# A change to a kernel

A Trainium2 kernel in Tile for eight cores. Each change is traced through the code before it is run; then its result is given, and at the end why.

## The inputs

From the reference program:

~~~python
kernel_name = 'mk_macaron_d1_jaxref_r4_230e6f'
~~~

The reference program's inputs, by name, type and shape, before any split over the cores:

~~~text
L0_attn_X: bfloat16 [1, 4096, 256]
L0_attn_Wq: bfloat16 [256, 256]
L0_attn_Wk: bfloat16 [256, 256]
L0_attn_Wv: bfloat16 [256, 256]
L0_attn_Wo: bfloat16 [256, 256]
L0_attn_We: bfloat16 [32, 256]
L0_ffn_w_gate: bfloat16 [704, 256]
L0_ffn_w_up: bfloat16 [704, 256]
L0_ffn_w_down: bfloat16 [256, 704]
~~~

## The kernel

This version passes the check below.

~~~python
import math
import concourse.bass as bass
from concourse import mybir
F32 = mybir.dt.float32
BF = mybir.dt.bfloat16
I32 = mybir.dt.int32
I16 = mybir.dt.int16
OP = mybir.AluOpType
AF = mybir.ActivationFunctionType
AX = mybir.AxisListType
ALL = ("core_a", "core_b", "hbm")
GROUPS = [list(range(8))]
D = 256
INNER = 704
BLK = 16
NT = 4
SHARD = INNER // 8
HALF = INNER // 2
DEPTH = 64
SHIFT_ROW = 48
OCT = 128.0 / math.log(2.0)
SHIFT = 70.0
DVE_EVERY = 6
def input_shard_spec():
    return {
        "L0_attn_X": (None, ALL, None),
        "L0_attn_Wq": (ALL, None),
        "L0_attn_Wk": (ALL, None),
        "L0_attn_Wv": (ALL, None),
        "L0_ffn_w_gate": (ALL, None),
        "L0_ffn_w_up": (ALL, None),
        "L0_ffn_w_down": (ALL, None),
    }
def kernel(tc, ins, outs):
    nc = tc.nc
    x_in = ins["L0_attn_X"]
    out = outs[0]
    from contextlib import ExitStack
    with ExitStack() as ctx:
        const = ctx.enter_context(tc.tile_pool(name="const", bufs=1))
        big = ctx.enter_context(tc.tile_pool(name="big", bufs=1))
        work = ctx.enter_context(tc.tile_pool(name="work", bufs=4))
        small = ctx.enter_context(tc.tile_pool(name="small", bufs=8))
        ppool = ctx.enter_context(tc.tile_pool(name="ppool", bufs=16))
        ps_sc = ctx.enter_context(tc.tile_pool(name="ps_sc", bufs=1, space=bass.MemoryType.PSUM))
        ps_pv = ctx.enter_context(tc.tile_pool(name="ps_pv", bufs=1, space=bass.MemoryType.PSUM))
        ps_mi = ctx.enter_context(tc.tile_pool(name="ps_mi", bufs=1, space=bass.MemoryType.PSUM))
        def bc(ap, n):
            return ap.unsqueeze(2).to_broadcast([ap.shape[0], ap.shape[1], n])
        xraw = const.tile([128, NT, D], BF, name="xraw")
        xv = x_in[0, :, :].rearrange("(t p) d -> p t d", p=128)
        wraw = const.tile([128, 688], BF, name="wraw")
        nc.sync.dma_start(out=wraw[0:SHARD, 0:256], in_=ins["L0_ffn_w_gate"][:, :])
        nc.scalar.dma_start(out=wraw[0:SHARD, 256:512], in_=ins["L0_ffn_w_up"][:, :])
        nc.gpsimd.dma_start(out=xraw[:, 0, :], in_=xv[:, 0, :])
        nc.sync.dma_start(out=xraw[:, 1:NT, :], in_=xv[:, 1:NT, :])
        nc.scalar.dma_start(out=wraw[:, 512:688],
                            in_=ins["L0_ffn_w_down"][:, :].rearrange("n (q i) -> (n q) i", q=4))
        identf = const.tile([128, 128], F32, name="identf")
        nc.gpsimd.memset(identf[:], 1.0)
        nc.gpsimd.affine_select(out=identf[:], in_=identf[:], pattern=[[-1, 128]], base=0,
                                channel_multiplier=1, compare_op=OP.is_equal, fill=0.0)
        ident = const.tile([128, 128], BF, name="ident")
        nc.gpsimd.tensor_copy(ident[:], identf[:])
        nat = {}
        for nm in ("q", "k"):
            nat[nm] = const.tile([128, D], BF, name="nat" + nm)
            nc.gpsimd.memset(nat[nm][:], 0.0)
        for nm in ("q", "k"):
            w = ins["L0_attn_W" + nm]
            for h in range(2):
                nc.sync.dma_start(out=nat[nm][64 * h:64 * h + 16, :], in_=w[16 * h:16 * h + 16, :])
                nc.sync.dma_start(out=nat[nm][64 * h + 16:64 * h + 48, :], in_=ins["L0_attn_We"][:, :])
        natv = const.tile([32, D], BF, name="natv")
        nc.sync.dma_start(out=natv[:], in_=ins["L0_attn_Wv"][:, :])
        nato = const.tile([128, 2, D], BF, name="nato")
        nc.sync.dma_start(out=nato[:], in_=ins["L0_attn_Wo"][:, :].rearrange("(a p) d -> p a d", p=128))
        rowm = const.tile([1, 3, 128], F32, name="rowm")
        nc.gpsimd.memset(rowm[:], 0.0)
        for h in range(2):
            b = 64 * h
            nc.gpsimd.memset(rowm[:, 0, b:b + 16], 0.25 * OCT)
            nc.gpsimd.memset(rowm[:, 0, b + 16:b + 48], 0.1 * OCT)
            nc.gpsimd.memset(rowm[:, 1, b + SHIFT_ROW:b + SHIFT_ROW + 1], -SHIFT * OCT)
            nc.gpsimd.memset(rowm[:, 2, b + SHIFT_ROW:b + SHIFT_ROW + 2], 1.0)
        mhalf = const.tile([128, NT], F32, name="mhalf")
        nc.gpsimd.memset(mhalf[:], -0.5)
        spare = const.tile([128, 256], BF, name="spare")
        nc.gpsimd.memset(spare[:], 0.0)
        ones = const.tile([128, 1], F32, name="ones")
        nc.gpsimd.memset(ones[:], 1.0)
        one1 = const.tile([1, 1], F32, name="one1")
        nc.gpsimd.memset(one1[:], 1.0)
        clk = {"pe": 0.0, "act": 0.0, "dve": 0.0, "pool": 0.0}
        LAT = {"pe": 0.2, "act": 0.2, "dve": 0.14, "pool": 0.2}
        cur = [None]
        chains = []
        class Chain:
            def __init__(self, g, pri, t=0.0, tol=0.02):
                self.g, self.pri, self.t, self.tol = g, pri, t, tol
                self.ended = False
                self.req = None
                self.resume()
            def resume(self):
                prev, cur[0] = cur[0], self
                try:
                    self.req = next(self.g)
                except StopIteration:
                    self.ended = True
                cur[0] = prev
            def start(self):
                if self.req[0] == "ev":
                    return math.inf
                at = max(self.t, clk[self.req[0]])
                for ring in self.req[2:]:
                    at = max(at, ring.free())
                return at
        in_order = [False]
        def spawn(g, pri, tol=0.02, at=None):
            if in_order[0]:
                for _ in g:
                    pass
                return
            t = at if at is not None else (cur[0].t if cur[0] else 0.0)
            chains.append(Chain(g, pri, t, tol))
        def now():
            return cur[0].t
        def delay(x):
            cur[0].t += x
        class Ring:
            def __init__(self, n):
                self.n, self.out = n, []
            def free(self):
                k = len(self.out) - self.n
                return -1.0 if k < 0 else math.inf if self.out[k] is None else self.out[k]
            def take(self):
                self.out.append(None)
                return len(self.out) - 1
            def give(self, k):
                self.out[k] = now()
            def live(self):
                return sum(x is None for x in self.out[-self.n:])
        class Slots:
            def __init__(self):
                self.at = [-1.0] * 3
                self.beside = 0
            def free(self):
                return min(math.inf if x is None else x for x in self.at)
            def take(self, beside=False):
                i = min(range(3), key=lambda i: math.inf if self.at[i] is None else self.at[i])
                assert self.at[i] is not None
                self.at[i] = None
                self.beside += beside
                return i, ps_sc.tile([128, 2, 512], F32, name="sc", tag=f"sc{i}"), beside
            def give(self, tk):
                self.at[tk[0]] = now()
                self.beside -= tk[2]
        class Beside:
            def free(self):
                return math.inf if attending[0] and sc_ring.beside >= LIMIT else sc_ring.free()
        LIMIT = 1
        attending, heavy = [False], [0]
        sc_ring, beside = Slots(), Beside()
        pd_ring, p_ring, h_ring = Ring(6), Ring(12), Ring(5)
        mi_ring = Ring(1)
        def grab(shape, dtype, name, cost):
            yield ("pe", cost, mi_ring)
            return ps_mi.tile(shape, dtype, name=name, tag="mi"), mi_ring.take()
        marks = {}
        def mark(what):
            marks[what] = now()
        def need(what):
            yield ("ev", lambda: marks.get(what))
        def drive():
            while chains:
                chains.sort(key=lambda c: c.pri)
                for c in list(chains):
                    while not c.ended and c.req[0] == "ev":
                        t = c.req[1]()
                        if t is None:
                            break
                        c.t = max(c.t, t)
                        c.resume()
                chains[:] = [c for c in chains if not c.ended]
                if not chains:
                    return
                st = [(c.start(), c) for c in chains]
                at = min(x for x, _ in st)
                if at == math.inf:
                    raise RuntimeError("every chain waits: " + str([(c.pri, c.req) for c in chains]))
                first = next(c for x, c in st if x <= at + 1e-9)
                for x, c in st:
                    if c.req[0] == first.req[0] and x <= at + (c.tol if c.pri < first.pri - 0.05 else 0.02):
                        at, first = x, c
                        break
                e, cost = first.req[0], first.req[1]
                clk[e] = at + cost
                first.t = at + cost + LAT[e]
                first.resume()
                if first.ended:
                    chains.remove(first)
        def moments(xs, tagp):
            T = len(xs)
            st = small.tile([128, T, 6], F32, name="ln_st" + tagp)
            mv = small.tile([128, T, 2], F32, name="ln_mv" + tagp)
            r = small.tile([128, T], F32, name="ln_r" + tagp)
            for i, xa in enumerate(xs):
                yield ("dve", 0.34)
                nc.vector.bn_stats(out=st[:, i, :], in_=xa)
            yield ("dve", 0.07 * T)
            for i in range(T):
                nc.vector.bn_aggr(out=mv[:, i, :], in_=st[:, i, :])
            yield ("pool", 0.9)
            nc.gpsimd.tensor_scalar(out=r[:], in0=mv[:, :, 1], scalar1=1e-5, scalar2=None, op0=OP.add)
            nc.gpsimd.tensor_tensor(out=r[:], in0=r[:], in1=mhalf[:, 0:T], op=OP.pow)
            return mv, r
        def normalize(xa, oa, mv, r, i):
            yield ("dve", 0.33)
            nc.vector.tensor_scalar(out=oa, in0=xa, scalar1=mv[:, i, 0:1], scalar2=r[:, i:i + 1],
                                    op0=OP.subtract, op1=OP.mult)
        def layernorm(xa, oa, tagp):
            mv, r = yield from moments([xa], tagp)
            yield from normalize(xa, oa, mv, r, 0)
        def quant(src, dst, N, floor, tagp, R=128):
            nb = N // BLK
            us = N / 960.0 + 0.065
            s3 = src.rearrange("p (b k) -> p b k", k=BLK)
            am = small.tile([R, nb], F32, name="q_am" + tagp)
            inv = small.tile([R, nb], F32, name="q_inv" + tagp)
            yield ("dve", us)
            nc.vector.tensor_reduce(out=am[:], in_=s3, axis=AX.X, op=OP.max, apply_absolute_value=True)
            yield ("dve", 0.08)
            nc.vector.tensor_scalar(out=am[:], in0=am[:], scalar1=1.0 / 6.0, scalar2=floor, op0=OP.mult, op1=OP.max)
            yield ("dve", nb * 8 / 960.0)
            nc.vector.reciprocal(inv[:], am[:])
            v = work.tile([R, N], F32, name="q_v" + tagp, bufs={"h": 5, "x": 4}.get(tagp, 1))
            c = work.tile([R, N], BF, name="q_c" + tagp, bufs={"h": 5, "x": 4}.get(tagp, 1))
            v3 = v[:].rearrange("p (b k) -> p b k", k=BLK)
            yield ("dve", us)
            nc.vector.scalar_tensor_tensor(out=v3, in0=s3, scalar=1.0 - 2.0 ** -22, in1=bc(inv[:], BLK),
                                           op0=OP.mult, op1=OP.mult)
            yield ("dve", us / 2 + 0.03)
            nc.vector.tensor_scalar(out=c[:].bitcast(I16), in0=v[:].bitcast(I16).rearrange("p (n w) -> p n w", w=2)[:, :, 1],
                                    scalar1=0x7F80, scalar2=None, op0=OP.bitwise_and)
            yield ("dve", us / 4 + 0.04)
            nc.vector.tensor_scalar(out=c[:], in0=c[:], scalar1=1.0, scalar2=1.5 * 2.0 ** 22, op0=OP.max, op1=OP.mult)
            yield ("dve", us)
            nc.vector.tensor_add(v[:], v[:], c[:])
            yield ("dve", us)
            nc.vector.tensor_sub(v[:], v[:], c[:])
            yield ("dve", us)
            nc.vector.tensor_mul(dst.rearrange("p (b k) -> p b k", k=BLK), v3, bc(am[:], BLK))
        GATHER = 4.2
        def gather(dst, src, pat, kind="repeat"):
            yield ("pool", GATHER)
            with tc.collective(replica_groups=GROUPS, shared_outs=[dst], sems=1) as cc:
                (recv,) = cc.sems
                inc = cc.remote_dma_broadcast_einops(dst, src, remote_sem=recv, **{kind: pat})
                cc.wait_inc(recv, inc, acquire=[dst])
        def evac(dst, src, cost):
            if attending[0]:
                yield ("dve", cost)
                nc.vector.tensor_copy(dst, src)
            else:
                yield ("act", cost)
                nc.scalar.copy(dst, src)
        wall = const.tile([128, 8, 608], BF, name="wall")
        wq = const.tile([128, 688], BF, name="wq")
        wsend = const.tile([128, 608], BF, name="wsend")
        nc.gpsimd.memset(wsend[:, 352:608], 0.0)
        def weights_in():
            yield from quant(wraw[0:SHARD, 0:512], wq[0:SHARD, 0:512], 512, 1e-12, "wi", SHARD)
            pw, tk = yield from grab([128, 352], BF, "pw", 0.5)
            for a in range(4):
                nc.tensor.transpose(pw[:, a * SHARD:(a + 1) * SHARD], wq[0:SHARD, a * 128:(a + 1) * 128],
                                    ident[0:SHARD, 0:SHARD])
            yield from evac(wsend[:, 0:352], pw[:, 0:352], 0.36)
            mi_ring.give(tk)
            yield from gather(wall[:, :, 0:352], wsend[:, 0:352], "R p f -> S p R f")
            mark("in")
        def weights_down():
            yield from quant(wraw[:, 512:688], wq[:, 512:688], 176, 1e-12, "wd")
            pw, tk = yield from grab([128, 256], BF, "pw", 0.4)
            for a in range(2):
                nc.tensor.transpose(pw[0:SHARD, a * 128:(a + 1) * 128],
                                    wq[:, 512 + a * SHARD:512 + (a + 1) * SHARD], ident[:])
            yield ("act", 0.35)
            for a in range(2):
                nc.scalar.copy(
                    wsend[0:SHARD, 352 + a * 128:352 + (a + 1) * 128].rearrange("p (q n) -> p n q", q=4),
                    pw[0:SHARD, a * 128:(a + 1) * 128].rearrange("p (n q) -> p n q", q=4))
            mi_ring.give(tk)
            yield from gather(wall[:, :, 352:608], wsend[:, 352:608], "R p f -> S p R f")
            mark("down")
        wT = {}
        wvT = const.tile([128, 2, 32], BF, name="wvT")
        woT = const.tile([128, 2, 256], BF, name="woT")
        qscale = const.tile([128, 1], F32, name="qscale")
        qbias = const.tile([128, 1], F32, name="qbias")
        kbias = const.tile([128, 1], F32, name="kbias")
        def attn_weights():
            psr, tk = yield from grab([128, 3], F32, "psr", 1.2)
            for i in range(3):
                nc.tensor.matmul(psr[:, i:i + 1], lhsT=rowm[:, i, :], rhs=one1[:], start=True, stop=True)
            yield ("act", 0.2)
            for i, dst in enumerate((qscale, qbias, kbias)):
                nc.scalar.copy(dst[:], psr[:, i:i + 1])
            mi_ring.give(tk)
            for nm in ("q", "k"):
                p, tk = yield from grab([128, 2, 128], BF, "pwt", 0.3)
                for a in range(2):
                    nc.tensor.transpose(p[:, a, :], nat[nm][:, a * 128:(a + 1) * 128], ident[:])
                yield ("act", 0.26)
                wT[nm] = const.tile([128, 2, 128], BF, name="wT" + nm)
                nc.scalar.copy(wT[nm][:], p[:])
                mi_ring.give(tk)
            p, tk = yield from grab([128, 2, 32], BF, "pwt", 0.3)
            for a in range(2):
                nc.tensor.transpose(p[:, a, :], natv[:, a * 128:(a + 1) * 128], ident[0:32, 0:32])
            yield ("act", 0.12)
            nc.scalar.copy(wvT[:], p[:])
            mi_ring.give(tk)
            p, tk = yield from grab([128, 2, 2, 128], BF, "pwt", 0.5)
            for a in range(2):
                for b in range(2):
                    nc.tensor.transpose(p[:, a, b, :], nato[:, b, a * 128:(a + 1) * 128], ident[:])
            yield ("act", 0.5)
            nc.scalar.copy(woT[:], p[:].rearrange("p a b n -> p a (b n)"))
            mi_ring.give(tk)
            mark("attn")
        def transpose2(src_bf, name):
            pt, tk = yield from grab([128, 2, 128], BF, "pt2", 0.3)
            for a in range(2):
                nc.tensor.transpose(pt[:, a, :], src_bf[:, a * 128:(a + 1) * 128], ident[:])
            xt = work.tile([128, 2, 128], BF, name=name)
            yield from evac(xt[:], pt[:], 0.24)
            mi_ring.give(tk)
            return xt
        def quant_x(xn, tagp):
            xq = work.tile([128, D], BF, name="xq")
            yield from quant(xn, xq[:], D, 1e-12, "x")
            return (yield from transpose2(xq, "xqT"))
        hold = [False]
        def ffn(xqT, xres, dst, alone=""):
            yield from need("in")
            hT = work.tile([SHARD, 8, 128], BF, name="hT")
            ends, order = [], []
            def half(f, pri):
                yield ("ev", lambda: None if hold[0] else 0.0)
                yield ("pe", 0.8, beside, h_ring)
                tk, hk = sc_ring.take(True), h_ring.take()
                ps = tk[1]
                for gu in range(2):
                    for k in range(2):
                        nc.tensor.matmul(ps[:, gu, 0:HALF], lhsT=xqT[:, k, :],
                                         rhs=wall[:, 4 * f:4 * f + 4, (2 * gu + k) * SHARD:(2 * gu + k + 1) * SHARD],
                                         start=(k == 0), stop=(k == 1))
                th = work.tile([128, HALF], F32, name="th", bufs=5)
                yield ("act", 0.34)
                nc.scalar.activation(out=th[:], in_=ps[:, 0, 0:HALF], func=AF.Tanh, scale=0.5)
                yield ("dve", 0.43)
                nc.vector.scalar_tensor_tensor(out=th[:], in0=th[:], scalar=1.0, in1=ps[:, 0, 0:HALF],
                                               op0=OP.add, op1=OP.mult)
                yield ("dve", 0.43)
                nc.vector.tensor_mul(th[:], th[:], ps[:, 1, 0:HALF])
                sc_ring.give(tk)
                cur[0].pri = pri
                hq = work.tile([128, HALF], BF, name="hq", bufs=5)
                yield from quant(th[:], hq[:], HALF, 2e-12, "h")
                ph, mk = yield from grab([SHARD, 4, 128], BF, "ph", 0.5)
                for k in range(4):
                    nc.tensor.transpose(ph[:, k, :], hq[:, k * SHARD:(k + 1) * SHARD], ident[:])
                yield from evac(hT[:, 4 * f:4 * f + 4, :], ph[:], 0.4)
                mi_ring.give(mk)
                h_ring.give(hk)
                order.append(f)
                ends.append(now())
            for f in range(2):
                spawn(half(f, cur[0].pri + 0.01 * f - 0.02),
                      cur[0].pri + 0.01 * f - (4.0 if attending[0] or "x1" in marks else 0.02), cur[0].tol)
            yield from need("down")
            if alone:
                po = hot[alone][:, 0:D]
            else:
                yield ("ev", lambda: max(ends) if len(ends) == 2 else None)
                yield ("pe", 1.2, beside)
                tk = sc_ring.take(True)
                po = tk[1][:, 0, 0:D]
            for f in range(2):
                if alone:
                    yield ("ev", lambda f=f: ends[f] if len(ends) > f else None)
                    yield ("pe", 0.7)
                    adding[0] = f == 0
                for i in range(4):
                    k = 4 * order[f] + i
                    q, a = divmod(k, 2)
                    nc.tensor.matmul(po, lhsT=hT[:, k, :],
                                     rhs=wall[0:SHARD, :, 352 + a * 128 + q * 32:352 + a * 128 + (q + 1) * 32],
                                     start=(f == 0 and i == 0), stop=(f == 1 and i == 3))
            yield ("dve", 0.34)
            nc.vector.scalar_tensor_tensor(out=dst, in0=po, scalar=0.25, in1=xres, op0=OP.mult, op1=OP.add)
            if not alone:
                sc_ring.give(tk)
        hot, adding = {}, [False]
        def keep_warm(key, end):
            hot[key] = ps_pv.tile([128, 512], F32, name="hot" + key, tag="pv")
            while end not in marks:
                yield ("ev", lambda: None if adding[0] else 0.0)
                yield ("pe", 0.11)
                if adding[0]:
                    continue
                nc.tensor.matmul(hot[key][:, 256:512], lhsT=ident[:], rhs=spare[:], start=True, stop=True)
                delay(0.05)
        xn1 = big.tile([128, NT, D], F32, name="xn1")
        x1 = [big.tile([128, D], F32, name=f"x1_{t}") for t in range(NT)]
        KT, QT, V = {}, {}, {}
        vts = []
        for t in range(NT):
            vt = big.tile([128, 8, 2, 32], BF, name=f"V{t}")
            nc.gpsimd.memset(vt[:], 1.0)
            vts.append(vt)
        first = []
        def moments_in():
            first.extend((yield from moments([xraw[:, t, :] for t in range(NT)], "r")))
            mark("moments")
        def stage1(t):
            yield from need("moments")
            yield from normalize(xraw[:, t, :], xn1[:, t, :], *first, t)
            xqT = yield from quant_x(xn1[:, t, :], "a")
            yield from ffn(xqT, xraw[:, t, :], x1[t][:], alone="" if t else "first")
            mark("x1")
            xb = work.tile([128, D], BF, name="xb")
            yield from layernorm(x1[t][:], xb[:], "b")
            xbT = yield from transpose2(xb, "xbT")
            xall = big.tile([128, 8, 2, 128], BF, name=f"xall{t}")
            if t == 0:
                hold[0] = True
            yield from gather(xall[:].rearrange("p r a n -> p r (a n)"), xbT[:].rearrange("p a n -> p (a n)"),
                              "R p f -> S p R f")
            yield from need("attn")
            def project(nm):
                dst = big.tile([128, 2, 512], BF, name=f"{nm}T{t}")
                tk = None
                for c in range(2):
                    yield ("pe", 0.65) if c else ("pe", 0.65, beside)
                    if not c:
                        tk = sc_ring.take(True)
                        ps = tk[1]
                    for k in range(2):
                        nc.tensor.matmul(ps[:, c, :], lhsT=wT[nm][:, k, :], rhs=xall[:, 4 * c:4 * c + 4, k, :],
                                         start=(k == 0), stop=(k == 1))
                for c in range(2):
                    act = not attending[0] and c == 0
                    yield ("act", 0.57) if act else ("dve", 0.62)
                    if nm == "q" and act:
                        nc.scalar.activation(out=dst[:, c, :], in_=ps[:, c, :], func=AF.Identity, scale=qscale[:],
                                             bias=qbias[:])
                    elif nm == "q":
                        nc.vector.tensor_scalar(out=dst[:, c, :], in0=ps[:, c, :], scalar1=qscale[:], scalar2=qbias[:],
                                                op0=OP.mult, op1=OP.add)
                    elif act:
                        nc.scalar.activation(out=dst[:, c, :], in_=ps[:, c, :], func=AF.Identity, bias=kbias[:])
                    else:
                        nc.vector.tensor_scalar(out=dst[:, c, :], in0=ps[:, c, :], scalar1=kbias[:], scalar2=None,
                                                op0=OP.add)
                sc_ring.give(tk)
                (KT if nm == "k" else QT)[t] = dst
                mark((nm, t))
                if nm == "q":
                    hold[0] = False
            spawn(project("k"), cur[0].pri - 8.02, cur[0].tol)
            spawn(project("q"), cur[0].pri - 8.01, cur[0].tol)
            pv_, tk = yield from grab([128, 8, 32], F32, "pvp", 0.5)
            for r in range(8):
                for k in range(2):
                    nc.tensor.matmul(pv_[:, r, :], lhsT=xall[:, r, k, :], rhs=wvT[:, k, :],
                                     start=(k == 0), stop=(k == 1))
            yield from evac(vts[t][:, :, :, 0:16], pv_[:].rearrange("p r (h e) -> p r h e", h=2), 0.33)
            mi_ring.give(tk)
            V[t] = vts[t]
            mark(("v", t))
        recs = const.tile([128, NT, 4, 4], F32, name="recs")
        flag = const.tile([1, 1], I32, name="flag")
        LEAST, MOST = 1e-33, 1e30
        def check_sums():
            for s in range(NT):
                yield from need(("sums", s))
            yield from need("last")
            rf = recs[:].rearrange("p s i j -> p (s i j)")
            ok = small.tile([128, 16 * NT], F32, name="ok", bufs=1)
            yield ("dve", 0.13)
            nc.vector.tensor_scalar(out=ok[:], in0=rf, scalar1=LEAST, scalar2=None, op0=OP.is_ge)
            yield ("dve", 0.13)
            nc.vector.scalar_tensor_tensor(out=ok[:], in0=rf, scalar=MOST, in1=ok[:], op0=OP.is_le, op1=OP.mult)
            okc = small.tile([128, 1], F32, name="okc", bufs=1)
            yield ("dve", 0.13)
            nc.vector.tensor_reduce(out=okc[:], in_=ok[:], axis=AX.X, op=OP.min)
            oks = small.tile([128, 16], BF, name="oks", bufs=1)
            yield ("dve", 0.08)
            nc.vector.tensor_copy(oks[:], okc[:].to_broadcast([128, 16]))
            oka = small.tile([128, 8, 16], BF, name="oka", bufs=1)
            yield from gather(oka[:], oks[:], "R p f -> S p R f")
            bad = small.tile([128, 1], F32, name="bad", bufs=1)
            yield ("dve", 0.2)
            nc.vector.tensor_reduce(out=bad[:], in_=oka[:].rearrange("p r f -> p (r f)"), axis=AX.X, op=OP.min)
            yield ("dve", 0.08)
            nc.vector.tensor_scalar(out=bad[:], in0=bad[:], scalar1=-1.0, scalar2=1.0, op0=OP.mult, op1=OP.add)
            pf, tk = yield from grab([1, 1], F32, "pf", 0.3)
            nc.tensor.matmul(pf[:], lhsT=bad[:], rhs=ones[:], start=True, stop=True)
            yield ("dve", 0.08)
            nc.vector.tensor_scalar(out=flag[:], in0=pf[:], scalar1=1.0, scalar2=None, op0=OP.min)
            mi_ring.give(tk)
        def stage2(s, pvs):
            os_ = work.tile([128, 8, 32], BF, name="os")
            pt, tk = yield from grab([128, 4, 4, 32], F32, "pvt", 1.0)
            for i in range(4):
                nc.tensor.transpose(pt[:, i, :, :].rearrange("p j e -> p (j e)"), pvs[:, i * 128:(i + 1) * 128], identf[:])
            rec = recs[:, s, :, :]
            yield ("dve", 0.1)
            nc.vector.tensor_scalar(out=rec, in0=pt[:, :, :, 16], scalar1=1e-37, scalar2=None, op0=OP.max)
            yield ("dve", 0.13)
            nc.vector.reciprocal(rec, rec)
            yield ("dve", 0.56)
            for c in range(2):
                for h in range(2):
                    j = 2 * c + h
                    nc.vector.tensor_mul(os_[:, 4 * c:4 * c + 4, 16 * h:16 * h + 16], pt[:, :, j, 0:16],
                                         bc(rec[:, :, j], 16))
            mi_ring.give(tk)
            mark(("sums", s))
            oa = work.tile([128, 8, 32], BF, name="oa")
            yield from gather(oa[:], os_[:], "R p S f -> S p R f", kind="rearrange")
            oT = yield from transpose2(oa[:].rearrange("p r f -> p (r f)"), "oT")
            po, tk = yield from grab([128, D], F32, "po", 0.5)
            for k in range(2):
                nc.tensor.matmul(po[:], lhsT=oT[:, k, :], rhs=woT[:, k, :], start=(k == 0), stop=(k == 1))
            heavy[0] += 1
            x2 = work.tile([128, D], F32, name="x2", bufs=2)
            yield ("dve", 0.34)
            nc.vector.tensor_add(x2[:], po[:], x1[s][:])
            mi_ring.give(tk)
            xn = work.tile([128, D], F32, name="xn", bufs=2)
            yield from layernorm(x2[:], xn[:], "c")
            if s == NT - 1:
                mark("last")
            xqT = yield from quant_x(xn[:], "b")
            yo = work.tile([128, D], BF, name="yo")
            yield from ffn(xqT, x2[:], yo[:], alone="last" if s == NT - 1 else "")
            heavy[0] -= 1
            if s == NT - 1:
                mark("out")
            yall = work.tile([128, 8, D], BF, name="yall", bufs=1)
            yield from gather(yall[:], yo[:], "R p f -> S p R f")
            nc.sync.dma_start(
                out=out[0, :, :].rearrange("(r q p) d -> q p r d", q=NT, p=128)[s], in_=yall[:])
        pvt, count, taken = {}, {}, {0: 0.0}
        def take_pv(s):
            pvs = work.tile([128, 512], F32, name="pvs", bufs=2)
            yield ("dve", 0.6)
            nc.vector.tensor_copy(pvs[:], pvt[s][:])
            taken[s + 1] = now()
            if s == NT - 1:
                spawn(keep_warm("last", "out"), 9.0)
            spawn(stage2(s, pvs), 2.6 + 0.1 * s)
        def unit_pv(s, u, halves):
            t, r = divmod(u, 8)
            yield from need(("v", t))
            yield ("ev", lambda: taken.get(s))
            yield ("ev", lambda: max(x[1] for x in halves) if all(x[1] is not None for x in halves) else None)
            yield ("pe", 0.55)
            k = count.get(s, 0)
            count[s] = k + 1
            if k == 0:
                pvt[s] = ps_pv.tile([128, 512], F32, name="pv", tag="pv")
            for c in range(2):
                for h in range(2):
                    j = 2 * c + h
                    nc.tensor.matmul(pvt[s][32 * j:32 * j + 32, :], lhsT=V[t][:, r, h, :], rhs=halves[c][0](h),
                                     start=(k == 0), stop=(k == 31), tile_position=(0, 32 * j))
            for x in halves:
                x[2].give(x[3])
            if k == 31:
                spawn(take_pv(s), 0)
        def exp_act(sc, tk, half):
            yield ("act", 0.905, p_ring)
            half[2], half[3] = p_ring, p_ring.take()
            pt = ppool.tile([128, 2, 512], BF, name="P", bufs=12)
            nc.scalar.activation(out=pt[:], in_=sc[:], func=AF.Exp, scale=1.0 / OCT)
            sc_ring.give(tk)
            half[0] = lambda h: pt[:, h, :]
            half[1] = now()
        nd = [0]
        def exp_dve(sc, tk, half):
            yield ("dve", 1.15, pd_ring)
            half[2], half[3] = pd_ring, pd_ring.take()
            pt = ppool.tile([128, 1024], I16, name="Pd", bufs=6)
            nc.vector.tensor_scalar(out=pt[:], in0=sc[:].rearrange("p a n -> p (a n)"), scalar1=127.0 * 128.0,
                                    scalar2=0.0, op0=OP.add, op1=OP.max)
            sc_ring.give(tk)
            cur[0].pri = 2.5
            fr = ppool.tile([128, 1024], I16, name="fr", bufs=2)
            f2 = ppool.tile([128, 1024], BF, name="f2", bufs=2)
            yield ("dve", 0.34)
            nc.vector.tensor_scalar(out=fr[:], in0=pt[:], scalar1=127, scalar2=None, op0=OP.bitwise_and)
            yield ("dve", 0.34)
            nc.vector.tensor_scalar(out=f2[:], in0=fr[:], scalar1=-128.0, scalar2=0.3395 / 128.0, op0=OP.add,
                                    op1=OP.mult)
            yield ("dve", 0.6)
            nc.vector.tensor_mul(f2[:], f2[:], fr[:])
            yield ("dve", 0.6)
            nc.vector.tensor_add(pt[:], pt[:], f2[:])
            half[0] = lambda h: pt[:, h * 512:(h + 1) * 512].bitcast(BF)
            half[1] = now()
            nd[0] -= 1
        def scores():
            gap = 0
            for n in range(NT * 32):
                s, u = divmod(n, 32)
                t, r = divmod(u, 8)
                attending[0] = ("q", s) in marks and ("k", t) in marks
                yield from need(("q", s))
                yield from need(("k", t))
                attending[0] = True
                halves = [[None] * 4, [None] * 4]
                for c in range(2):
                    yield ("pe", 0.42, sc_ring)
                    tk = sc_ring.take()
                    sc = tk[1]
                    for h in range(2):
                        nc.tensor.matmul(sc[:, h, :],
                                         lhsT=KT[t][DEPTH * h:DEPTH * (h + 1), r // 4, (r % 4) * 128:(r % 4 + 1) * 128],
                                         rhs=QT[s][DEPTH * h:DEPTH * (h + 1), c, :], start=True, stop=True)
                    gap += 1
                    if gap >= (8 if heavy[0] else 4) and nd[0] < 2 and u < 29 and ("v", NT - 1) in marks:
                        gap = 0
                        nd[0] += 1
                        spawn(exp_dve(sc, tk, halves[c]), 0)
                    else:
                        spawn(exp_act(sc, tk, halves[c]), 0)
                spawn(unit_pv(s, u, halves), 1)
            attending[0] = False
        E = mybir.EngineType
        with tc.manual_schedule(engines={E.PE, E.Activation, E.DVE}):
            spawn(keep_warm("first", ("k", 0)), 9.0, 0.02, 2.0)
            spawn(weights_in(), 1.8, 0.25)
            spawn(stage1(0), 2.0, 0.25)
            spawn(moments_in(), 1.7)
            spawn(attn_weights(), 2.05)
            spawn(weights_down(), 1.95)
            for t in range(1, NT):
                spawn(stage1(t), 2.1 + 0.1 * t)
            spawn(scores(), 0)
            spawn(check_sums(), 5.0)
            drive()
        def true_max():
            for h in range(2):
                rows = slice(DEPTH * h, DEPTH * (h + 1))
                m = work.tile([128, 32], F32, name="m", bufs=2)
                for s in range(NT):
                    for r in range(8):
                        mx = small.tile([128, NT], F32, name="mx")
                        for t in range(NT):
                            tk = sc_ring.take()
                            ps = tk[1]
                            sc_ring.give(tk)
                            for c in range(2):
                                nc.tensor.matmul(ps[:, c, :], lhsT=QT[s][rows, r // 4, (r % 4) * 128:(r % 4 + 1) * 128],
                                                 rhs=KT[t][rows, c, :], start=True, stop=True)
                            nc.vector.tensor_reduce(out=mx[:, t:t + 1], in_=ps[:].rearrange("p c n -> p (c n)"),
                                                    axis=AX.X, op=OP.max)
                        nc.vector.tensor_reduce(out=m[:, s * 8 + r:s * 8 + r + 1], in_=mx[:], axis=AX.X, op=OP.max)
                nc.vector.tensor_scalar(out=m[:], in0=m[:], scalar1=-1.0, scalar2=-SHIFT * OCT, op0=OP.mult, op1=OP.add)
                for i in range(2):
                    part = work.tile([128, 32], BF, name="part", bufs=2)
                    nc.vector.tensor_copy(part[:], m[:])
                    nc.vector.tensor_sub(m[:], m[:], part[:])
                    mi_ring.take()
                    pt = ps_mi.tile([32, 128], BF, name="mT", tag="mi")
                    nc.tensor.transpose(pt[:], part[:], ident[:])
                    row = work.tile([32, 128], BF, name="row", bufs=2)
                    nc.vector.tensor_copy(row[:], pt[:])
                    at = DEPTH * h + SHIFT_ROW + i
                    for s in range(NT):
                        nc.sync.dma_start(out=QT[s][at:at + 1, :, :].rearrange("o c (r n) -> o (c r) n", n=128),
                                          in_=row[8 * s:8 * s + 8, :])
        redo = nc.values_load(flag[0:1, 0:1], min_val=0, max_val=1)
        with tc.If(redo > 0):
            in_order[0] = True
            cur[0] = Chain(iter(()), 0)
            true_max()
            pvt.clear()
            count.clear()
            for s in range(NT):
                for u in range(32):
                    t, r = divmod(u, 8)
                    halves = [[None] * 4, [None] * 4]
                    for c in range(2):
                        tk = sc_ring.take()
                        sc = tk[1]
                        for h in range(2):
                            nc.tensor.matmul(sc[:, h, :],
                                             lhsT=KT[t][DEPTH * h:DEPTH * (h + 1), r // 4, (r % 4) * 128:(r % 4 + 1) * 128],
                                             rhs=QT[s][DEPTH * h:DEPTH * (h + 1), c, :], start=True, stop=True)
                        spawn(exp_act(sc, tk, halves[c]), 0)
                    spawn(unit_pv(s, u, halves), 1)
~~~

## The check

Each version is built for the chip and then run in the instruction-level simulator with its race detector on. The run must end, and the outputs must be finite and agree with the reference within bounds. A version can fail by a data race, a semaphore race, a deadlock, NaN or inf, wrong values, a read of memory that it has not written, or a refusal by the build. The simulator fills memory that was never written with NaN and refuses most reads of bytes that still belong to an earlier tile. Tile gives a tile its slot at its first write; tiles of one tag take their slots in the order in which the code first writes them, while other ready work may be reordered; a deadlock over slots is found when the kernel is built.

## Change 1, to the kernel above

~~~diff
--- before.py
+++ after.py
@@ -439,33 +439,34 @@
                               "R p f -> S p R f")
             yield from need("attn")
             def project(nm):
-                dst = big.tile([128, 2, 512], BF, name=f"{nm}T{t}")
-                tk = None
-                for c in range(2):
-                    yield ("pe", 0.65) if c else ("pe", 0.65, beside)
-                    if not c:
-                        tk = sc_ring.take(True)
-                        ps = tk[1]
+                dst = [big.tile([128, 512], BF, name=f"{nm}T{t}{c}") for c in range(2)]
+                (KT if nm == "k" else QT)[t] = dst
+                yield ("pe", 0.6, beside)
+                tk = sc_ring.take(True)
+                ps = tk[1]
+                ends = []
+                def part(c):
+                    if c:
+                        yield ("pe", 0.6)
                     for k in range(2):
                         nc.tensor.matmul(ps[:, c, :], lhsT=wT[nm][:, k, :], rhs=xall[:, 4 * c:4 * c + 4, k, :],
                                          start=(k == 0), stop=(k == 1))
-                for c in range(2):
-                    act = not attending[0] and c == 0
+                    act = not attending[0] and nm == "k"
                     yield ("act", 0.57) if act else ("dve", 0.62)
-                    if nm == "q" and act:
-                        nc.scalar.activation(out=dst[:, c, :], in_=ps[:, c, :], func=AF.Identity, scale=qscale[:],
-                                             bias=qbias[:])
-                    elif nm == "q":
-                        nc.vector.tensor_scalar(out=dst[:, c, :], in0=ps[:, c, :], scalar1=qscale[:], scalar2=qbias[:],
+                    if nm == "q":
+                        nc.vector.tensor_scalar(out=dst[c][:], in0=ps[:, c, :], scalar1=qscale[:], scalar2=qbias[:],
                                                 op0=OP.mult, op1=OP.add)
                     elif act:
-                        nc.scalar.activation(out=dst[:, c, :], in_=ps[:, c, :], func=AF.Identity, bias=kbias[:])
+                        nc.scalar.activation(out=dst[c][:], in_=ps[:, c, :], func=AF.Identity, bias=kbias[:])
                     else:
-                        nc.vector.tensor_scalar(out=dst[:, c, :], in0=ps[:, c, :], scalar1=kbias[:], scalar2=None,
+                        nc.vector.tensor_scalar(out=dst[c][:], in0=ps[:, c, :], scalar1=kbias[:], scalar2=None,
                                                 op0=OP.add)
-                sc_ring.give(tk)
-                (KT if nm == "k" else QT)[t] = dst
-                mark((nm, t))
+                    mark((nm, t, c))
+                    ends.append(now())
+                    if len(ends) == 2:
+                        sc_ring.give(tk)
+                spawn(part(1), cur[0].pri + 0.1)
+                yield from part(0)
                 if nm == "q":
                     hold[0] = False
             spawn(project("k"), cur[0].pri - 8.02, cur[0].tol)
@@ -571,6 +572,7 @@
             k = count.get(s, 0)
             count[s] = k + 1
             if k == 0:
+                mark("pv")
                 pvt[s] = ps_pv.tile([128, 512], F32, name="pv", tag="pv")
             for c in range(2):
                 for h in range(2):
@@ -617,19 +619,20 @@
             for n in range(NT * 32):
                 s, u = divmod(n, 32)
                 t, r = divmod(u, 8)
-                attending[0] = ("q", s) in marks and ("k", t) in marks
-                yield from need(("q", s))
-                yield from need(("k", t))
+                attending[0] = ("q", s, 0) in marks and ("k", t, r // 4) in marks
+                yield from need(("k", t, r // 4))
+                yield from need(("q", s, 0))
                 attending[0] = True
                 halves = [[None] * 4, [None] * 4]
                 for c in range(2):
+                    yield from need(("q", s, c))
                     yield ("pe", 0.42, sc_ring)
                     tk = sc_ring.take()
                     sc = tk[1]
                     for h in range(2):
                         nc.tensor.matmul(sc[:, h, :],
-                                         lhsT=KT[t][DEPTH * h:DEPTH * (h + 1), r // 4, (r % 4) * 128:(r % 4 + 1) * 128],
-                                         rhs=QT[s][DEPTH * h:DEPTH * (h + 1), c, :], start=True, stop=True)
+                                         lhsT=KT[t][r // 4][DEPTH * h:DEPTH * (h + 1), (r % 4) * 128:(r % 4 + 1) * 128],
+                                         rhs=QT[s][c][DEPTH * h:DEPTH * (h + 1), :], start=True, stop=True)
                     gap += 1
                     if gap >= (8 if heavy[0] else 4) and nd[0] < 2 and u < 29 and ("v", NT - 1) in marks:
                         gap = 0
@@ -641,7 +644,7 @@
             attending[0] = False
         E = mybir.EngineType
         with tc.manual_schedule(engines={E.PE, E.Activation, E.DVE}):
-            spawn(keep_warm("first", ("k", 0)), 9.0, 0.02, 2.0)
+            spawn(keep_warm("first", "pv"), 9.0, 0.02, 2.0)
             spawn(weights_in(), 1.8, 0.25)
             spawn(stage1(0), 2.0, 0.25)
             spawn(moments_in(), 1.7)
@@ -664,8 +667,8 @@
                             ps = tk[1]
                             sc_ring.give(tk)
                             for c in range(2):
-                                nc.tensor.matmul(ps[:, c, :], lhsT=QT[s][rows, r // 4, (r % 4) * 128:(r % 4 + 1) * 128],
-                                                 rhs=KT[t][rows, c, :], start=True, stop=True)
+                                nc.tensor.matmul(ps[:, c, :], lhsT=QT[s][r // 4][rows, (r % 4) * 128:(r % 4 + 1) * 128],
+                                                 rhs=KT[t][c][rows, :], start=True, stop=True)
                             nc.vector.tensor_reduce(out=mx[:, t:t + 1], in_=ps[:].rearrange("p c n -> p (c n)"),
                                                     axis=AX.X, op=OP.max)
                         nc.vector.tensor_reduce(out=m[:, s * 8 + r:s * 8 + r + 1], in_=mx[:], axis=AX.X, op=OP.max)
@@ -681,8 +684,9 @@
                     nc.vector.tensor_copy(row[:], pt[:])
                     at = DEPTH * h + SHIFT_ROW + i
                     for s in range(NT):
-                        nc.sync.dma_start(out=QT[s][at:at + 1, :, :].rearrange("o c (r n) -> o (c r) n", n=128),
-                                          in_=row[8 * s:8 * s + 8, :])
+                        for c in range(2):
+                            nc.sync.dma_start(out=QT[s][c][at:at + 1, :].rearrange("o (r n) -> o r n", n=128),
+                                              in_=row[8 * s + 4 * c:8 * s + 4 * c + 4, :])
         redo = nc.values_load(flag[0:1, 0:1], min_val=0, max_val=1)
         with tc.If(redo > 0):
             in_order[0] = True
@@ -699,7 +703,7 @@
                         sc = tk[1]
                         for h in range(2):
                             nc.tensor.matmul(sc[:, h, :],
-                                             lhsT=KT[t][DEPTH * h:DEPTH * (h + 1), r // 4, (r % 4) * 128:(r % 4 + 1) * 128],
-                                             rhs=QT[s][DEPTH * h:DEPTH * (h + 1), c, :], start=True, stop=True)
+                                             lhsT=KT[t][r // 4][DEPTH * h:DEPTH * (h + 1), (r % 4) * 128:(r % 4 + 1) * 128],
+                                             rhs=QT[s][c][DEPTH * h:DEPTH * (h + 1), :], start=True, stop=True)
                         spawn(exp_act(sc, tk, halves[c]), 0)
                     spawn(unit_pv(s, u, halves), 1)
~~~

### Trace

1. The hunks in order.
   - `project`: `dst` changes from one [128, 2, 512] bf16 tile to two [128, 512] tiles, registered in `KT`/`QT` at once. The second half moves into a spawned `part(1)`. Marks become `(nm, t, c)`, and one `sc` slot is given back when `ends` has two entries.
   - `unit_pv`: `mark("pv")` is added at `k == 0`, next to the `pv` tile (`ps_pv`, tag `pv`, bufs=1).
   - `scores`: needs the per-half marks and uses new indices.
   - `keep_warm("first", ...)`: its end changes from `("k", 0)` to `"pv"`.
   - `true_max`, its row DMA and the redo loop: re-indexed to `[r // 4]` and `[c]`.

2. Tiles and names. For t = 0 the names are `kT00`, `kT01`, `qT00`, `qT01`, and for t = 3 `kT30` and so on, all distinct. Each tile is 1024 B per partition, so two equal the old 2048 B and space does not grow.

3. Could a reader meet an unwritten half? `KT[t] = dst` now precedes the writes. At n = 0 (s=0, t=0, r=0) `scores` needs `("k",0,0)`, `("q",0,0)`, then `("q",0,c)`. At n = 4, r // 4 = 1 and `("k",0,1)` is needed. At n = 127, s=3, t=3, r=7, `("k",3,1)`. Each mark follows the instruction that writes that half, and Tile adds the semaphore for the read-after-write. Every consumer inside the scheduled region is covered.

4. Slot bookkeeping in `project`. `sc_ring.take(True)` happens once. `part(0)` and `part(1)` write `ps[:, 0, :]` and `ps[:, 1, :]`, each 512 fp32 = 2048 B, one bank each, so the two accumulation groups (k = 0, 1) never share a zero region. The second part to finish sees `len(ends) == 2` and gives the slot. Closures over `ps`, `tk`, `ends`, `nm` belong to one `project` call. `part(1)` asks only for `pe` and then ACT or DVE, so it cannot wait on a ring held by its own owner. This is sound.

5. Operand legality. The evacuation reads PSUM fp32 and writes bf16 SBUF on ScalarE or VectorE, with [128,1] scalars; both engines may read PSUM. `rhs=QT[s][c][64h:64h+64, :]` is [64, 512] and `lhsT` is [64, 128], the same start partitions for both operands (0 or 64).

6. The redo path. `true_max` takes query block r from `QT[s][r // 4]` at columns (r % 4)*128, and keys `KT[t][c]`, which matches the old layout. The row DMA for c=1, s=3 reads `row[28:32, :]` and writes 4 × 128 elements into `QT[3][1]`; rows 24..27 go to c=0. That covers all eight blocks.

7. `keep_warm` and the `pv` tag. `hot["first"]` and `pvt[0]` share tag `pv` with bufs=1, so one slot serves both. The `pv` tile can have the slot only after the release of `hot["first"]`, and a release depends on all accessors of the tile. Question: can a `hot` matmul be issued after the first `pv` matmul?

8. The loop reads: `while end not in marks:`, then `yield ("ev", ...)`, then `yield ("pe", 0.11)`, then `if adding[0]: continue`, then the matmul into `hot[key][:, 256:512]`. The marks are tested before the two yields and not after. A chain parked on `("pe", 0.11)` therefore issues one more matmul whatever was marked meanwhile.

9. Where is the chain parked when `mark("pv")` runs? After each matmul it parks on `ev`, and the next pass of `drive` begins by resolving events: with `adding[0]` False the lambda returns 0.0 and the chain moves to `("pe", 0.11)` before any chain is picked. `unit_pv` runs its mark only when picked for its own `("pe", 0.55)`. So at the mark `keep_warm` is parked on `pe`, unless `adding[0]` is True.

10. Could `adding[0]` be True then? The "first" ffn sets it True at f = 0 and False at f = 1. K, Q and V of block 0 derive from `x1[0]`, which is written after f = 1, and the "last" ffn comes after `pv` results of s = 3. At the first `unit_pv` it is therefore False, and the `continue` is not taken.

11. Order on the TensorE queue. The `unit_pv` resume runs `mark("pv")`, allocates `pvt[0]` and emits its four matmuls without a yield. Some later pick resumes `keep_warm`: it emits one matmul into `hot["first"]` and only then sees `"pv"` in marks and ends. Nothing else removes that parked chain; `drive` continues until `chains` is empty.

12. Before the change the same extra matmul followed `mark(("k", 0))`. The `pv` tile then came later: scores, an exp of 0.905 on ACT and `need(("v", 0))` stand between, time in which the parked chain gets its pick. The new mark removes that distance completely.

13. Consequence. `manual_schedule` names `E.PE`, so PE instructions keep the emitted order: first `pv` matmul, later the last `hot` matmul. The first `pv` write waits for the slot, the slot waits for the release of `hot["first"]`, the release waits for the last `hot` matmul, and that matmul stands behind the `pv` write on the same in-order engine. This is a cycle, independent of data. The Trainium skill's TensorE page says matmuls start and complete in program order, so the engine offers no way round it.

14. Weighing. The split of K and Q, its marks and the redo indices close. The fault at the `pv` tag occurs on every schedule the cost clock can produce, since step 9 fixes the parked state. It should be met at build time as a slot deadlock. A read-back complaint about old tile bytes is a lesser possibility, since slot handover should stop first.

Verdict before the run: it deadlocks (chance of passing: 4 in 100).

### Result

The version deadlocked.

~~~text
concourse.bass_interp.DeadlockException: Deadlock detected!
Tile pv_639 (needed by I-640, InstMatmult from kernel.py::580) is waiting for a slot of tag 'pv' (without tag= or offset=, a tile's tag is its name) of pool 'ps_pv' (bufs=1); all of that tag's slots are held by hotfirst_190.
If the tiles on a line above must be live at the same time, raise bufs= for their tag or give some of them another tag.
Core 0, ins I-641, InstMatmult from kernel.py::580 deadlocked waiting for instruction I-640, InstMatmult from kernel.py::580 to start in instruction I-641
Core 0, ins I-642, InstMatmult from kernel.py::580 deadlocked waiting for instruction I-641, InstMatmult from kernel.py::580 to start in instruction I-642
Core 0, ins I-648, InstMatmult from kernel.py::633 deadlocked waiting for instruction I-643, InstMatmult from kernel.py::580 to start in instruction I-648
Core 0, ins I-649, InstMatmult from kernel.py::633 deadlocked waiting for instruction I-648, InstMatmult from kernel.py::633 to start in instruction I-649
Core 0, ins I-655, InstMatmult from kernel.py::372 deadlocked waiting for instruction I-649, InstMatmult from kernel.py::633 to start in instruction I-655
Core 0, ins I-656, InstMatmult from kernel.py::372 deadlocked waiting for instruction I-655, InstMatmult from kernels/tile_own_e
~~~

## Trying a fix

Steps 8 to 13 found it. `pv_639`, needed by I-640, waits for tag `pv` (bufs=1), held by `hotfirst_190`. The parked `keep_warm` pick likely emitted its last write behind I-640; the message is cut before showing it. The end must be tested again after `yield ("pe", 0.11)`.

~~~diff
--- before.py
+++ after.py
@@ -408,5 +408,5 @@
                 yield ("ev", lambda: None if adding[0] else 0.0)
                 yield ("pe", 0.11)
-                if adding[0]:
+                if adding[0] or end in marks:
                     continue
                 nc.tensor.matmul(hot[key][:, 256:512], lhsT=ident[:], rhs=spare[:], start=True, stop=True)
~~~

A parked chain picked after `mark("pv")` now goes back to the loop test and ends without a matmul, so every access to `hot["first"]` precedes the first `pv` write on the TensorE queue. The `"last"` chain only loses a filler matmul after `"out"`. No tile or count is added. The remaining risk is a second fault in the split `project` or the redo row DMA, hidden by the early stop; the trace found none. Chance of passing: 90 in 100.

The patched version passed the check.

The patched version passed, so with the new end test no slot deadlock is left and the split `project` builds and gives right values; it was not run on a chip. The patch cures the fault for the check and keeps the whole change. It gives up only a filler matmul that was still parked when an end mark fell. The late hot matmul, which the try called likely, is read from the code. No run tested the redo path's hunks alone.

## Why change 1 failed

The deciding rule is that the only slot of a `bufs=1` tag is freed after its tile's last accessor; it comes from Tile's release rule and the code's `bufs=1`, and the message shows the slot still held. That becomes a cycle because the new mark falls just before the first `pv` matmul and `manual_schedule` keeps the late `hot` matmul behind it on the in-order TensorE. Before the change, the mark `("k", 0)` fell well before the first `pv` matmul, with the scores, the exp and `need(("v", 0))` between, so the parked chain had its pick first.

On a chip. The build stops while the instructions are being ordered, so no program exists and nothing reaches a chip.

The trace in hindsight. The forecast before the run was right. Steps 8, 9, 11 and 13 decided it. The message settles the doubt left in step 14 between a slot deadlock and a complaint about old bytes. Step 12's timing and step 10's value of `adding[0]` are read from the code, not run separately. The patched version alters only the test after the yields, and its pass bears out that the fault lay there.

To carry over. When a generator's end mark stands close to the first write of a tile that must reuse the slot the generator's tile holds, check whether the generator can still emit an access after its last test of that mark, in the order the engine keeps.
